# A change to a kernel

A Trainium2 kernel in raw Bass. Each change is traced through the code before it is run; then its result is given, and at the end why.

## The inputs

The reference program's inputs, by name, type and shape:

~~~text
x: float32 [32, 64, 256]
ctx_2048: float32 [32, 1601, 256]
L0_xattn_Wq: float32 [256, 2048]
L0_xattn_Wk: float32 [256, 512]
L0_xattn_Wv: float32 [256, 512]
L0_xattn_Wo: float32 [2048, 256]
L0_xattn_q_norm_w: float32 [128]
L0_xattn_k_norm_w: float32 [128]
L0_attn_w_f: float32 [256, 256]
L0_attn_w_i: float32 [256, 256]
L0_attn_w_v: float32 [256, 256]
L0_attn_w_q: float32 [256, 256]
L0_attn_w_ro: float32 [256, 256]
L0_attn_w_aux: float32 [256, 256]
L0_attn_w_up: float32 [256, 256]
L0_attn_w_gate: float32 [256, 256]
L0_attn_w_down: float32 [256, 256]
L0_attn_init_state: float32 [256]
L0_ffn_gate_w: float32 [64, 256]
L0_ffn_w_gate: float32 [64, 256, 128]
L0_ffn_w_up: float32 [64, 256, 128]
L0_ffn_w_down: float32 [64, 128, 256]
~~~

## The kernel

This version passes the check below. Parts that the changes do not touch are left out, as marked.

~~~python
import itertools
from contextlib import ExitStack
import concourse.bass as bass
from concourse import mybir
F32 = mybir.dt.float32
F32R = mybir.dt.float32r
ACT = mybir.ActivationFunctionType
ALU = mybir.AluOpType
AX_X = mybir.AxisListType.X
P = 128
LN_EPS = 1e-5
RMS_EPS = 1e-6
LOWEST = -3.0e38
def wait_from(eng, sem, count):
    if not isinstance(count, int) or count > 0:
        eng.wait_ge(sem, count)
# ... lines 17 to 20 left out
class Memory:
    def __init__(self, nc, ctx, stage):
        self.nc, self.ctx, self.stage = nc, ctx, stage
    def sbuf(self, name, shape, dtype=F32):
        return self.ctx.enter_context(self.nc.sbuf_tensor(f"{self.stage}_{name}", shape, dtype))
    def psum(self, name, shape, dtype=F32):
        return self.ctx.enter_context(self.nc.psum_tensor(f"{self.stage}_{name}", shape, dtype))
    def sem(self, name):
        return self.ctx.enter_context(self.nc.semaphore(f"{self.stage}_{name}"))
def query_stage(nc, d):
    B, S, D = d["x"].shape
    T = B * S
    NT = T // P
# ... lines 34 to 37 left out
    NH = d["Wq"].shape[1] // P
# ... lines 39 to 41 left out
    TPG = GT // P
    PPB = HQ * S // P
    with ExitStack() as ctx:
# ... lines 45 to 65 left out
        tp = [m.psum(f"tp{i}", [P, GT]) for i in range(2)]
        qp = [m.psum(f"qp{i}", [P, GT]) for i in range(2)]
        ssq = [m.psum(f"ssq{i}", [P, GB, PPB]) for i in range(2)]
# ... lines 69 to 134 left out
        def _(dve):
            def normalize(g):
                dve.wait_ge(rstd_ready, g + 1)
                for t in range(g * TPG, (g + 1) * TPG):
                    dve.tensor_scalar(xn[:, t], x_sb[:, t], mv[:, t, 0:1], rstd[:, t:t + 1],
                                      ALU.subtract, ALU.mult).then_inc(xn_ready, 1)
            for g in range(NG):
# ... lines 142 to 148 left out
                dve.tensor_scalar(var[:, g * TPG:(g + 1) * TPG], mv[:, g * TPG:(g + 1) * TPG, 1], LN_EPS, None,
                                  ALU.add).then_inc(var_ready, 1)
# ... lines 151 to 154 left out
            dve.tensor_tensor(wqk[:], norm_w[:, 0:1], norm_w[:, 1:2], ALU.mult).then_inc(wqk_ready, 1)
# ... lines 156 to 164 left out
            def mean_squares(g, k):
                dve.wait_ge(ssq_ready, g * BAT + (k + 1))
                dve.tensor_scalar(msq[:, bass.ds(g * GB, GB), k * PPB:(k + 1) * PPB], ssq[k % 2][:], 1.0 / P,
                                  RMS_EPS, ALU.mult, ALU.add).then_inc(msq_ready, 1)
            def group(g, first):
                for h in range(NH):
# ... lines 171 to 176 left out
                    dve.tensor_scalar(qw[:, k % 2, :, i], qp[h % 2][:].rearrange("p (b s) -> p b s", s=S),
                                      wqk[:, 0:1], None, ALU.mult).then_inc(qw_ready, 1)
# ... lines 179 to 205 left out
        def _(pe):
            pe.wait_ge(const_ready, 4)
            for n in range(XB):
# ... lines 209 to 212 left out
                for t in range(TPG):
                    last = pe.transpose(tp[n % 2][:, t * P:(t + 1) * P], xn[:, g * TPG + t, c * P:(c + 1) * P],
                                        ident[:])
                last.then_inc(tp_ready, 1)
            pe.wait_ge(lo_ready, XB)
            pe.wait_ge(w_split_lo, C)
            def squares(g, k):
                pe.wait_ge(sq_ready, g * NH + (k + 1) * HQ)
                wait_from(pe, msq_ready, g * BAT + (k - 1))
                for b in range(GB):
                    for j in range(PPB):
                        rows = sq[:, k % 2, b].rearrange("p h s -> p (h s)")[:, j * P:(j + 1) * P]
                        last = pe.matmul(ssq[k % 2][:, b, j:j + 1], rows, ones[:, 0:1], start=True, stop=True,
                                         skip_group_check=True)
                last.then_inc(ssq_ready, 1)
            def group(g, first):
                for h in range(NH):
                    if not (first and h < 2):
                        pe.wait_ge(qw_ready, g * NH + (h - 1))
                    tok = bass.ds(g * GT, GT)
                    n = 0
                    for w, xs in ((w_hi, xT_hi), (w_hi, xT_lo), (w_lo, xT_hi)):
                        for c in range(C):
                            last = pe.matmul(qp[h % 2][:], w[:, c, h * P:(h + 1) * P], xs[:, c, tok],
                                             start=n == 0, stop=n == 3 * C - 1)
                            n += 1
                    last.then_inc(q_ready, 1)
                    if h % HQ == 0 and h:
                        squares(g, h // HQ - 1)
                squares(g, BAT - 1)
            group(0, True)
            if NG > 1:
                with pe.Fori(1, NG) as g:
                    group(g, False)
def attention_stage(nc, d):
    B, S, D = d["x"].shape
    KEYS = d["keys"]
    C = D // P
    KH = d["Wk"].shape[1] // P
    NH = d["Wq"].shape[1] // P
    QPK = NH // KH
    ROWS = QPK * S
    QT = ROWS // P
    PAIRS = NH * S // P
    PADDED = d["ctxT"].shape[3]
    TILES = bounds(PADDED, P)
    NT = len(TILES)
    SLOTS = [list(range(i, min(i + 2, NT))) for i in range(0, NT, 2)]
    NS = len(SLOTS)
    GROUPS = [list(range(i, min(i + 4, NT))) for i in range(0, NT, 4)]
    NGR = len(GROUPS)
    NC = 4
    piece = (PADDED // NC) // 2 * 2
    ends = [PADDED - piece * (NC - 1 - i) for i in range(NC)]
    CHUNKS = list(zip([0] + ends[:-1], ends))
    NSC = QT * NC
    SCORES = {0: [(0, 0), (1, 0)], 1: [(0, 1), (0, 2)], 2: [(1, 1), (0, 3)], 3: [(1, 2), (1, 3)]}
    COMPLETE = {2: 0, 3: 1}
    HALVES = bounds(KEYS, KEYS // 2 + 1)
    EXPS = {3: (0, 0), 4: (1, 0), 5: (0, 1), 6: (1, 1)}
    NE = len(EXPS)
    TURNED = {0: (0, 1), 1: (0, 2), 2: (0, 3), 5: (1, 0)}
    ORDER = [c for s in sorted(SCORES) for c in SCORES[s]]
    assert NS == 7 and NGR == 4 and QT == 2 and KH == 4
    def at(b, h, off, per, more):
        return b * (KH * per) + ((h + off) * per + more)
    def moved(b, h, off):
        return b * (KH // 2 * 16) + ((h + off) // 2 * 16 + 16)
    with ExitStack() as ctx:
        m = Memory(nc, ctx, "attn")
        c_raw = m.sbuf("c_raw", [P, C, PADDED])
        c_hi = m.sbuf("c_hi", [P, C, PADDED], F32R)
        c_lo = m.sbuf("c_lo", [P, C, PADDED], F32R)
        w_raw = m.sbuf("w_raw", [P, C, KH, 2, P])
        w_hi = m.sbuf("w_hi", [P, C, KH, 2 * P], F32R)
        w_lo = m.sbuf("w_lo", [P, C, KH, 2 * P], F32R)
        k_raw = m.sbuf("k_raw", [P, NT, P])
        k_sq = m.sbuf("k_sq", [P, 4, P])
        k_ss = m.sbuf("k_ss", [P, NT])
        k_ms = m.sbuf("k_ms", [P, NT])
        k_r = m.sbuf("k_r", [P, NT])
        k_unit = m.sbuf("k_unit", [P, 4, P])
        kT_hi = m.sbuf("kT_hi", [P, 2, NT * P], F32R)
        kT_lo = m.sbuf("kT_lo", [P, 2, NT * P], F32R)
        v_hi = m.sbuf("v_hi", [P, 2, NT, P], F32R)
        v_lo = m.sbuf("v_lo", [P, 2, NT, P], F32R)
        q_raw = m.sbuf("q_raw", [P, KH, ROWS])
        q_hi = m.sbuf("q_hi", [P, KH, ROWS], F32R)
        q_lo = m.sbuf("q_lo", [P, KH, ROWS], F32R)
        rq = m.sbuf("rq", [P, B * PAIRS])
        rqb = m.sbuf("rqb", [P, PAIRS])
        probs = m.sbuf("probs", [P, 2, QT, KEYS])
        pT = m.sbuf("pT", [P, 2, 2, 2, ROWS], F32R)
        piece_max = m.sbuf("piece_max", [P, QT, NC])
        row_max = m.sbuf("row_max", [P, QT])
        shift = m.sbuf("shift", [P, QT])
        den_parts = m.sbuf("den_parts", [P, 2, QT, 2])
# ... lines 310 to 316 stand in the diff
        eps = m.sbuf("eps", [P, 4])
        s_ps = [m.psum(f"s{i}", [P, 512]) for i in range(2)]
# ... lines 319 to 325 stand in the diff
        w_lo_ready = m.sem("w_lo_ready")
        c_loaded = m.sem("c_loaded")
        c_hi_ready = m.sem("c_hi_ready")
        c_lo_ready = m.sem("c_lo_ready")
        q_loaded = m.sem("q_loaded")
        q_hi_ready = m.sem("q_hi_ready")
        q_lo_ready = m.sem("q_lo_ready")
        rqb_ready = m.sem("rqb_ready")
        kv_ready = m.sem("kv_ready")
        v_hi_ready = m.sem("v_hi_ready")
        k_copied = m.sem("k_copied")
        v_lo_ready = m.sem("v_lo_ready")
        k_squared = m.sem("k_squared")
        k_summed = m.sem("k_summed")
        k_mean = m.sem("k_mean")
        k_r_ready = m.sem("k_r_ready")
        k_unit_ready = m.sem("k_unit_ready")
        kT_ready = m.sem("kT_ready")
        kT_hi_ready = m.sem("kT_hi_ready")
        kT_lo_ready = m.sem("kT_lo_ready")
        s_ready = m.sem("s_ready")
        s_copied = m.sem("s_copied")
        max_ready = m.sem("max_ready")
        shift_ready = m.sem("shift_ready")
        exp_ready = m.sem("exp_ready")
        den_ready = m.sem("den_ready")
        rden_ready = m.sem("rden_ready")
        rden_stored = m.sem("rden_stored")
        rden_b_ready = [m.sem(f"rden_b_ready{i}") for i in range(2)]
        pT_ready = m.sem("pT_ready")
# ... lines 356 to 362 stand in the diff
        block = ctx.enter_context(nc.Block())
        def pipeline(eng, step):
            step(-1, KH - 1, False, False, True)
            step(0, 0, True, False, True)
            for h in range(1, KH):
                step(0, h, True, True, h < KH - 1 or B > 1)
            if B > 2:
                with eng.Fori(1, B - 1) as b:
                    for h in range(KH):
                        step(b, h, True, True, True)
            if B > 1:
                for h in range(KH):
                    step(B - 1, h, True, True, h < KH - 1)
            step(B, 0, False, True, False)
        def j_bank(b, h, j):
            return ((h + 1) % 2 * NS + j) % 2
        def turned(b, h, j):
            off, i = (-1, j + 1) if j + 1 < NS else (0, 0)
            return off, i, ((h + off) % 2 * NS + i) % 2
        def s_bank(h, n):
            return s_ps[n % 2]
        def keys_of(tile):
            return min(TILES[tile][1], KEYS) - TILES[tile][0]
        def width(tiles):
            return TILES[tiles[-1]][1] - TILES[tiles[0]][0]
        def queries_after(b, h, scores, split):
            if scores and h == 0 and not (isinstance(b, int) and b == 0):
                split(b, KH - 1)
            if scores and h > 0 and not (isinstance(b, int) and b == B - 1):
                split(b + 1, h - 1)
        @block.sync
        def _(sp):
            for c in range(C):
                for n, w in enumerate((d["Wk"], d["Wv"])):
                    sp.dma_start(w_raw[:, c, :, n], w[c * P:(c + 1) * P, :].rearrange("p (h e) -> p h e", e=P)
                                 ).then_inc(w_loaded, 16)
            sp.dma_start(rq[:], d["rq"]).then_inc(w_loaded, 16)
            WEIGHTS = 16 * (2 * C + 1)
            def load_context(b):
                wait_from(sp, c_hi_ready, b * NS)
                wait_from(sp, c_lo_ready, b * NS)
                waits_here(sp, passed)
                sp.dma_start(c_raw[:], d["ctxT"][bass.ds(b, 1)].rearrange("a c p k -> (a p) c k")
                             ).then_inc(c_loaded, 16)
            def load_queries(b):
                wait_from(sp, q_lo_ready, b * KH)
                waits_here(sp, passed)
                sp.dma_start(q_raw[:].rearrange("p h r -> p (h r)"),
                             d["qT"][bass.ds(b, 1)].rearrange("a p h s -> (a p) (h s)")).then_inc(q_loaded, 16)
            load_context(0)
            load_queries(0)
            def step(b, h, scores, values, project):
                if scores and not (isinstance(b, int) and b == B - 1):
                    if h == 0:
                        load_context(b + 1)
                    if h == 1:
                        load_queries(b + 1)
                if scores:
                    sp.wait_ge(rden_ready, at(b, h, 0, 1, 1))
                    waits_here(sp, passed)
                    with nc.allow_non_contiguous_dma("256 numbers, a column each of two"):
                        sp.dma_start(d["rden"][bass.ds(b * KH + h, 1)].rearrange("u q p -> p (u q)"),
                                     rden[:, h % 2]).then_inc(rden_stored, 16)
                    sp.wait_ge(rden_stored, at(b, h, 0, 16, 16))
                    waits_here(sp, passed)
                    wait_from(sp, o_ready, at(b, h, 0, 1, -1))
                    waits_here(sp, passed)
                    sp.dma_start(rden_b[:, h % 2], d["rden"][bass.ds(b * KH + h, 1)].rearrange(
                        "u q p -> u (q p)").broadcast_to([P, ROWS])).then_inc(rden_b_ready[h % 2], 16)
                if values:
                    store_output(b, h)
            def store_output(b, h):
                hh = (h - 1) % KH
                bb = b if h > 0 else b - 1
                sp.wait_ge(o_ready, at(b, h, -1, 1, 1))
                waits_here(sp, passed)
                sp.dma_start(d["oT"][bass.ds(bb, 1), :, hh * QPK:(hh + 1) * QPK, :].rearrange(
                    "a p h s -> (a p) (h s)"), oT[:, hh % 2]).then_inc(o_stored[hh % 2], 16)
            pipeline(sp, step)
            for stored in o_stored:
                sp.wait_ge(stored, 8 * KH * B)
        @block.gpsimd
        def _(pool):
# ... lines 446 to 452 left out
            def norms(b, h, g):
# ... lines 454 to 456 left out
                pool.wait_ge(k_copied, at(b, h, 1, NS, tiles[-1] // 2 + 1))
                wait_from(pool, k_summed, at(b, h, 1, NGR, g))
                pool.tensor_tensor(k_sq[:rows, 0:n], k_raw[:rows, sl], k_raw[:rows, sl], ALU.mult
                                   ).then_inc(k_squared, 1)
                pool.wait_ge(k_summed, at(b, h, 1, NGR, g + 1))
                pool.tensor_tensor(k_ms[:rows, sl], k_ss[:rows, sl], eps[:rows, 0:n], ALU.add
# ... lines 463 to 469 left out
                pool.tensor_tensor(k_unit[:rows, 0:n], k_raw[:rows, sl],
                                   k_r[:rows, sl].unsqueeze(2).broadcast_to([rows, n, P]), ALU.mult
# ... lines 472 to 475 left out
            def step(b, h, scores, values, project):
# ... lines 477 to 479 left out
                for j in range(NS):
# ... lines 481 to 485 left out
                queries_after(b, h, scores, split_queries)
            pipeline(pool, step)
        @block.scalar
        def _(act):
            act.wait_ge(w_loaded, 16 * (2 * C + 1))
            for c in range(C):
                act.activation(w_hi[:, c], w_raw[:, c].rearrange("p h n e -> p h (n e)"), ACT.Copy
                               ).then_inc(w_hi_ready, 1)
            def split_context(b, j):
                a, z = TILES[SLOTS[j][0]][0], TILES[SLOTS[j][-1]][1]
                act.wait_ge(c_loaded, b * 16 + 16)
                wait_from(act, kv_ready, at(b, 0, -1, NS, NS + j + 1) - NS)
                act.activation(c_hi[:, :, a:z], c_raw[:, :, a:z], ACT.Copy).then_inc(c_hi_ready, 1)
            def split_queries(b, h):
                act.wait_ge(q_loaded, b * 16 + 16)
                wait_from(act, s_ready, at(b, h, -KH + 1, NSC, 0))
                act.activation(q_hi[:, h], q_raw[:, h], ACT.Copy).then_inc(q_hi_ready, 1)
            def exponentials(b, h, q, half):
                a, z = HALVES[half]
                act.wait_ge(shift_ready, at(b, h, 0, QT, q + 1))
                act.activation(probs[:, h % 2, q, a:z], probs[:, h % 2, q, a:z], ACT.Exp, bias=shift[:, q:q + 1],
                               scale=rqb[:, h * QT + q:h * QT + q + 1],
                               accum_out=den_parts[:, h % 2, q, half:half + 1]).then_inc(exp_ready, 1)
            def step(b, h, scores, values, project):
                first = isinstance(b, int) and b < 0
                if first:
                    for hh in range(KH):
                        split_queries(0, hh)
                    for j in range(NS):
                        split_context(0, j)
                for j in range(NS):
                    if scores if j == NS - 1 else values:
                        off, i, bank = turned(b, h, j)
                        n = len(SLOTS[i])
                        rows = keys_of(SLOTS[i][0])
                        act.wait_ge(pT_ready, at(b, h, off, NS, i + 1))
                        wait_from(act, pv_done, at(b, h, off, NS, i - 1))
                        act.activation(pT[:rows, bank, 0:n, 0], pT_ps[bank][:rows, 0:n], ACT.Copy
                                       ).then_inc(pT_hi_ready, 1)
                    if scores and j in EXPS:
                        exponentials(b, h, *EXPS[j])
                    if j in TURNED and (scores if TURNED[j][0] == 0 else project):
                        off, g = TURNED[j]
                        w = width(GROUPS[g])
                        a = TILES[GROUPS[g][0]][0]
                        act.wait_ge(kT_ready, at(b, h, off, NGR, g + 1))
                        wait_from(act, s_ready, at(b, h, off - 1, NSC, 0))
                        act.activation(kT_hi[:, (h + off) % 2, a:a + w], kT_ps[:, 0:w], ACT.Copy
                                       ).then_inc(kT_hi_ready, 1)
                    if project:
                        n = len(SLOTS[j])
                        rows = width(SLOTS[j][:1])
                        sl = slice(SLOTS[j][0], SLOTS[j][-1] + 1)
                        act.wait_ge(kv_ready, at(b, h, 1, NS, j + 1))
                        wait_from(act, pv_done, at(b, h, -1, NS, j + 1))
                        act.activation(v_hi[:rows, (h + 1) % 2, sl], kv_ps[j_bank(b, h, j)][:rows, 0:n, P:2 * P],
                                       ACT.Copy).then_inc(v_hi_ready, 1)
                        wait_from(act, k_unit_ready, at(b, h, 0, NGR, SLOTS[j][-1] // 4 + 1))
                        act.activation(k_raw[:rows, sl], kv_ps[j_bank(b, h, j)][:rows, 0:n, 0:P], ACT.Copy
                                       ).then_inc(k_copied, 1)
                    if project and h == KH - 2 and not (isinstance(b, int) and b == B - 1) and not first:
                        split_context(b + 1, j)
                queries_after(b, h, scores, split_queries)
            pipeline(act, step)
        @block.vector
        def _(dve):
            for c in range(C):
                dve.wait_ge(w_hi_ready, c + 1)
                dve.tensor_tensor(w_lo[:, c], w_raw[:, c].rearrange("p h n e -> p h (n e)"), w_hi[:, c],
                                  ALU.subtract).then_inc(w_lo_ready, 1)
            dve.wait_ge(w_loaded, 16 * (2 * C + 1))
            def split_context(b, j):
                a, z = TILES[SLOTS[j][0]][0], TILES[SLOTS[j][-1]][1]
                dve.wait_ge(c_hi_ready, b * NS + (j + 1))
                dve.tensor_tensor(c_lo[:, :, a:z], c_raw[:, :, a:z], c_hi[:, :, a:z], ALU.subtract
                                  ).then_inc(c_lo_ready, 1)
            def sum_squares(b, h, off, g):
                tiles = GROUPS[g]
                n, rows = len(tiles), width(tiles[:1])
                sl = slice(tiles[0], tiles[-1] + 1)
# ... lines 566 to 577 stand in the diff
                dve.tensor_tensor(den[:, par], den_parts[:, par, :, 0], den_parts[:, par, :, 1],
                                  ALU.add).then_inc(den_ready, 1)
                dve.wait_ge(den_ready, at(b, h, -1, 1, 1))
                wait_from(dve, rden_stored, at(b, h, -1, 16, -16))
# ... lines 582 to 591 stand in the diff
                z = min(z, KEYS)
                dve.wait_ge(s_ready, at(b, h, 0, NSC, n + 1))
                if n == 0:
                    wait_from(dve, pT_ready, at(b, h, -1, NS, 0))
                    wait_from(dve, max_ready, at(b, h, 0, QT, 0))
                dve.tensor_scalar(probs[:, h % 2, q, a:z], s_bank(h, n)[:, 0:z - a], 1.0, LOWEST,
                                  ALU.mult, ALU.max, accum_out=piece_max[:, q, c:c + 1]
                                  ).then_inc(s_copied, 1)
            def step(b, h, scores, values, project):
                first = isinstance(b, int) and b < 0
                if first:
                    for j in range(NS):
                        split_context(0, j)
                for j in range(NS):
                    if scores and j == 0 and h == 0:
                        wait_from(dve, exp_ready, at(b, 0, 0, NE, 0))
                        dve.tensor_copy(rqb[:], rq[:, bass.ds(b * PAIRS, PAIRS)]).then_inc(rqb_ready, 1)
                    if scores if j == NS - 1 else values:
                        off, i, bank = turned(b, h, j)
                        n = len(SLOTS[i])
                        rows = keys_of(SLOTS[i][0])
                        dve.wait_ge(pT_hi_ready, at(b, h, off, NS, i + 1))
# ... lines 614 to 620 stand in the diff
                        off, g = TURNED[j]
                        w = width(GROUPS[g])
                        a = TILES[GROUPS[g][0]][0]
                        par = (h + off) % 2
                        dve.wait_ge(kT_hi_ready, at(b, h, off, NGR, g + 1))
                        dve.tensor_tensor(kT_lo[:, par, a:a + w], kT_ps[:, 0:w], kT_hi[:, par, a:a + w],
                                          ALU.subtract).then_inc(kT_lo_ready, 1)
                    if project:
                        n = len(SLOTS[j])
                        rows = width(SLOTS[j][:1])
                        sl = slice(SLOTS[j][0], SLOTS[j][-1] + 1)
                        dve.wait_ge(k_copied, at(b, h, 1, NS, j + 1))
                        dve.tensor_tensor(v_lo[:rows, (h + 1) % 2, sl], kv_ps[j_bank(b, h, j)][:rows, 0:n, P:2 * P],
                                          v_hi[:rows, (h + 1) % 2, sl], ALU.subtract).then_inc(v_lo_ready, 1)
                    if scores and j in SCORES:
                        copy_scores(b, h, *SCORES[j][1])
                    if scores and j in COMPLETE:
                        q = COMPLETE[j]
                        dve.wait_ge(s_copied, at(b, h, 0, NSC, 1 + max(i for i, c in enumerate(ORDER) if c[0] == q)))
                        dve.wait_ge(rqb_ready, b + 1)
                        dve.tensor_reduce(row_max[:, q:q + 1], piece_max[:, q], AX_X, ALU.max).then_inc(max_ready, 1)
                        dve.wait_ge(max_ready, at(b, h, 0, QT, q + 1))
                        wait_from(dve, exp_ready, at(b, h, 0, NE, 0))
                        dve.tensor_scalar(shift[:, q:q + 1], row_max[:, q:q + 1],
                                          rqb[:, h * QT + q:h * QT + q + 1], -1.0, ALU.mult, ALU.mult
                                          ).then_inc(shift_ready, 1)
                    if project and h == KH - 2 and not (isinstance(b, int) and b == B - 1) and not first:
                        split_context(b + 1, j)
                    if values and j == 0:
                        denominators(b, h)
                    if scores and j == 0:
# ... lines 652 to 659 stand in the diff
            pe.wait_ge(consts, 4)
            pe.wait_ge(w_lo_ready, C)
            def project_slot(b, h, j):
                hh = (h + 1) % KH
                bank = kv_ps[j_bank(b, h, j)]
                if hh == 0:
                    pe.wait_ge(c_lo_ready, (b + 1) * NS + (j + 1))
                wait_from(pe, v_lo_ready, at(b, h, 1, NS, j - 1))
                for i, t in enumerate(SLOTS[j]):
                    a, z = TILES[t]
                    n = 0
                    for cs, w in ((c_hi, w_hi), (c_hi, w_lo), (c_lo, w_hi)):
                        for c in range(C):
                            last = pe.matmul(bank[:z - a, i], cs[:, c, a:z], w[:, c, hh], start=n == 0,
                                             stop=n == 3 * C - 1)
                            n += 1
                last.then_inc(kv_ready, 1)
            def score_piece(b, h, q, c):
                n = ORDER.index((q, c))
                a, z = CHUNKS[c]
                groups = 1 + max(t for t in range(NT) if TILES[t][0] < z) // 4
                pe.wait_ge(kT_lo_ready, at(b, h, 0, NGR, groups))
                pe.wait_ge(q_lo_ready, at(b, h, 0, 1, 1))
                wait_from(pe, s_copied, at(b, h, 0, NSC, n - 1))
                for i, (x, y) in enumerate(((q_hi, kT_hi), (q_hi, kT_lo), (q_lo, kT_hi))):
                    last = pe.matmul(s_bank(h, n)[:, 0:z - a], x[:, h, q * P:(q + 1) * P], y[:, h % 2, a:z],
                                     start=i == 0, stop=i == 2)
                last.then_inc(s_ready, 1)
            def turn_keys(b, h, off, g):
                pe.wait_ge(k_unit_ready, at(b, h, off, NGR, g + 1))
                wait_from(pe, kT_lo_ready, at(b, h, off, NGR, g))
                for i, t in enumerate(GROUPS[g]):
                    a, z = TILES[t]
                    last = pe.transpose(kT_ps[:, i * P:i * P + z - a], k_unit[:z - a, i], ident[:z - a, :z - a])
                last.then_inc(kT_ready, 1)
            def turn_probs(b, h, j):
                off, slot, bank = turned(b, h, j)
                behind = TILES[SLOTS[slot][-1]][1] > HALVES[0][1]
                pe.wait_ge(exp_ready, at(b, h, off, NE, NE if behind else NE // 2))
                wait_from(pe, pT_lo_ready, at(b, h, off, NS, slot - 1))
                par = (h + off) % 2
                for i, t in enumerate(SLOTS[slot]):
                    a = TILES[t][0]
                    n = keys_of(t)
                    for q in range(QT):
                        last = pe.transpose(pT_ps[bank][:n, i, q * P:(q + 1) * P], probs[:, par, q, a:a + n],
                                            ident[:])
                last.then_inc(pT_ready, 1)
            def add_values(b, h, j):
                par = (h - 1) % 2
                bank = (par * NS + j) % 2
# ... lines 711 to 724 stand in the diff
                    if scores if j == NS - 1 else values:
                        turn_probs(b, h, j)
                    if scores and j in SCORES:
                        score_piece(b, h, *SCORES[j][0])
                    if j in TURNED and (scores if TURNED[j][0] == 0 else project):
                        turn_keys(b, h, *TURNED[j])
                    if values:
                        add_values(b, h, j)
                    if project:
                        project_slot(b, h, j)
                    if scores and j in SCORES:
                        score_piece(b, h, *SCORES[j][1])
            pipeline(pe, step)
def recurrent_stage(nc, d):
    B, S, D = d["x"].shape
    T = B * S
    C = D // P
    NH = d["Wo"].shape[0] // P
    GT = min(512, T)
    GB = GT // S
    NG = T // GT
    NT = GT // P
    BT = P // S
    E = d["experts"]
    TOP = d["top"]
    CAP = d["capacity"]
    SLOTS = E * CAP
    N_IN = 6
    with ExitStack() as ctx:
        m = Memory(nc, ctx, "rec")
        wo = m.sbuf("wo", [P, NH, D])
        w_in = m.sbuf("w_in", [P, N_IN, C, D])
        w_ro = m.sbuf("w_ro", [P, C, D])
        w_down = m.sbuf("w_down", [P, C, D])
        init = m.sbuf("init", [P, C])
        router = m.sbuf("router", [P, C, E])
        oT = m.sbuf("oT", [P, 2, NH, BT, S])
        x = m.sbuf("x", [P, NT, D])
        x1 = m.sbuf("x1", [P, NT, D])
        x2 = m.sbuf("x2", [P, NT, D])
        xn = m.sbuf("xn", [P, NT, D])
        xT = m.sbuf("xT", [P, C, GT])
        stats = m.sbuf("stats", [P, NT, 6])
        mv = m.sbuf("mv", [P, NT, 2])
        var = m.sbuf("var", [P, NT])
        rstd = m.sbuf("rstd", [P, NT])
        neg_half = m.sbuf("neg_half", [P, NT])
        f = m.sbuf("f", [P, C, GT])
        g_ = m.sbuf("g", [P, C, GT])
        sv = m.sbuf("sv", [P, C, GT])
        states = m.sbuf("states", [P, C, GT])
        z = m.sbuf("z", [P, C, GT])
        sz = m.sbuf("sz", [P, C, GT])
        mlp = m.sbuf("mlp", [P, C, GT])
        ident = m.sbuf("ident", [P, P])
        before = m.sbuf("before", [P, P])
        ones = m.sbuf("ones", [P, P])
        slot_base = m.sbuf("slot_base", [P, E])
        top_logit = m.sbuf("top_logit", [P, NT])
        expd = m.sbuf("expd", [P, NT, E])
        esum = m.sbuf("esum", [P, NT])
        resum = m.sbuf("resum", [P, NT])
        probs = m.sbuf("probs", [P, NT, E])
        top8 = m.sbuf("top8", [P, NT, 8])
        rest = m.sbuf("rest", [P, NT, E])
        chosen = m.sbuf("chosen", [P, NT, E])
        taken = m.sbuf("taken", [P, E])
        tmp = m.sbuf("tmp", [P, NT, E])
        kept = m.sbuf("kept", [P, NT, E])
        code = m.sbuf("code", [P, NT, E])
        code8 = m.sbuf("code8", [P, NT, TOP])
        same = m.sbuf("same", [P, NT, TOP, E])
        place = m.sbuf("place", [P, NT, TOP], mybir.dt.int32)
        pair = m.sbuf("pair", [P, NT, TOP, 2])
        token = m.sbuf("token", [P, NT])
        zero = m.sbuf("zero", [P, NT * D])
        empty = m.sbuf("empty", [P, E, 2])
        y_ps = [m.psum(f"y{i}", [P, 512]) for i in range(2)]
        in_ps = [m.psum(f"in{i}", [P, GT]) for i in range(3)]
        t_ps = m.psum("t", [P, GT])
        l_ps = m.psum("l", [P, NT, E])
        n_ps = m.psum("n", [P, NT, E])
# ... lines 807 to 847 left out
        BY_ACT = [n for n, (w, _) in enumerate(FILLS) if w in (W_F, W_I, W_V, W_GATE)]
        BY_DVE = [n for n, (w, _) in enumerate(FILLS) if w in (W_V, W_GATE, W_UP)]
# ... lines 850 to 857 left out
        def _(sp):
# ... lines 859 to 863 left out
            def load_output(g, t):
                wait_from(sp, y_ready, g * NT + (t - 1))
                waits_here(sp, passed)
                for b in range(BT):
                    sp.dma_start(oT[:, t % 2, :, b], d["oT"][bass.ds(g * GB + t * BT + b, 1)].rearrange(
# ... lines 869 to 977 left out
        def _(dve):
            def add_output(g, t):
                dve.wait_ge(x_loaded, g * 16 + 16)
                dve.wait_ge(y_ready, g * NT + (t + 1))
                dve.tensor_tensor(x1[:, t], y_ps[t % 2][:, 0:D], x[:, t], ALU.add).then_inc(x1_ready, 1)
# ... lines 983 to 991 left out
            def norm(g, k):
# ... lines 993 to 997 left out
                dve.tensor_scalar(var[:], mv[:, :, 1], LN_EPS, None, ALU.add).then_inc(var_ready, 1)
# ... lines 999 to 1004 left out
                for t in range(NT):
                    dve.tensor_scalar(xn[:, t], src[:, t], mv[:, t, 0:1], rstd[:, t:t + 1],
                                      ALU.subtract, ALU.mult).then_inc(xn_ready, 1)
            def encode_places(g):
                link = linked(place_step, g * PLACE_STEPS)
                dve.wait_ge(counted, g * NT + NT)
                link(dve.scalar_tensor_tensor(out=tmp[:], in0=n_ps[:], scalar=float(-E),
                                              in1=slot_base[:].unsqueeze(1).broadcast_to([P, NT, E]),
                                              op0=ALU.mult, op1=ALU.add),
                     dve.scalar_tensor_tensor(out=kept[:], in0=n_ps[:], scalar=float(CAP), in1=chosen[:],
                                              op0=ALU.is_lt, op1=ALU.mult))
                link(dve.tensor_tensor(code[:], tmp[:], kept[:], ALU.mult))
# ... lines 1017 to 1019 left out
            def find_weights(g):
                link = linked(place_step, g * PLACE_STEPS + 3 + NT)
                link(dve.tensor_scalar(place[:], code8[:], -1.0, float(SLOTS), ALU.mult, ALU.add),
# ... lines 1023 to 1026 left out
            def pair_weights(g):
                link = linked(place_step, g * PLACE_STEPS + 5 + 2 * NT)
                link(*[dve.tensor_tensor(same[:, t], same[:, t],
                                         probs[:, t].unsqueeze(1).broadcast_to([P, TOP, E]), ALU.mult)
                       for t in range(NT)])
                for t in range(NT):
                    dve.tensor_reduce(pair[:, t, :, 0], same[:, t], AX_X, ALU.add).then_inc(pair_ready, 1)
                for t in range(NT):
                    link(dve.tensor_tensor(taken[:], taken[:], chosen[:, t], ALU.add))
                link(dve.tensor_scalar(token[:], token[:], float(GT), None, ALU.add))
            def body(g, more):
# ... lines 1038 to 1041 left out
                for c in range(C):
                    n = c * 3 + 2
                    dve.wait_ge(act_in, g * len(BY_ACT) + (n + 1))
                    dve.tensor_tensor(sv[:, c], in_ps[n % 3][:], sv[:, c], ALU.mult).then_inc(read_by_dve, 1)
                    dve.wait_ge(read_by_dve, g * len(BY_DVE) + (c + 1))
                    dve.tensor_tensor(g_[:, c], g_[:, c], sv[:, c], ALU.mult).then_inc(gated, 1)
# ... lines 1048 to 1050 left out
                    link(dve.scalar_tensor_tensor(out=gs, in0=fs, scalar=init[:, c:c + 1], in1=gs,
                                                  op0=ALU.mult, op1=ALU.add))
                    link(dve.memset(fs, 0.0))
                    link(dve.tensor_tensor_scan(states[:, c], f[:, c], g_[:, c], 0.0, ALU.mult, ALU.add))
                    if later and c == 0:
                        find_weights(g - 1)
                for c in range(C):
                    n = 3 * C + 2 * c
                    dve.wait_ge(act_in, g * len(BY_ACT) + (3 * C + c + 1))
                    dve.tensor_tensor(sv[:, c], in_ps[n % 3][:], sv[:, c], ALU.mult).then_inc(read_by_dve, 1)
                    dve.wait_ge(read_by_dve, g * len(BY_DVE) + (C + 2 * c + 1))
                    dve.wait_ge(in_ready, g * NF + (n + 2))
                    dve.tensor_tensor(mlp[:, c], in_ps[(n + 1) % 3][:], sv[:, c], ALU.mult
                                      ).then_inc(read_by_dve, 1)
                for c in range(C):
                    n = 5 * C + c
                    dve.wait_ge(in_ready, g * NF + (n + 1))
                    dve.tensor_tensor(z[:, c], in_ps[n % 3][:], states[:, c], ALU.mult).then_inc(z_ready, 1)
                for c in range(C):
                    dve.wait_ge(sz_ready, g * C + (c + 1))
                    dve.tensor_tensor(sz[:, c], z[:, c], sz[:, c], ALU.mult).then_inc(mixed, 1)
# ... lines 1072 to 1074 left out
                for t in range(NT):
                    dve.wait_ge(out_ready, g * NT + (t + 1))
                    dve.tensor_tensor(x2[:, t], in_ps[t % 3][:, 0:D], x1[:, t], ALU.add).then_inc(x2_ready, 1)
# ... lines 1078 to 1087 left out
                dve.tensor_scalar(top_logit[:], top_logit[:], -1.0, None, ALU.mult).then_inc(top_ready, 1)
                dve.wait_ge(exp_ready, g * NT + NT)
                link(dve.reciprocal(resum[:], esum[:]))
                link(dve.tensor_tensor(probs[:], expd[:], resum[:].unsqueeze(2).broadcast_to([P, NT, E]), ALU.mult))
# ... lines 1092 to 1110 left out
        def _(pe):
            pe.wait_ge(wo_loaded, 16)
            pe.wait_ge(consts, 12)
            def turn(g, k):
                pe.wait_ge(xn_ready, g * (2 * NT) + (k + 1) * NT)
                for c in range(C):
                    wait_from(pe, xT_ready, g * (2 * C) + (k * C + c))
                    for t in range(NT):
                        last = pe.transpose(t_ps[:, t * P:(t + 1) * P], xn[:, t, c * P:(c + 1) * P], ident[:])
                    last.then_inc(turned, 1)
                pe.wait_ge(xT_ready, g * (2 * C) + (k + 1) * C)
            def project_output(g, t):
                pe.wait_ge(o_loaded[t % 2], g * (NT // 2 * BT * 16) + BT * 16 * (t // 2 + 1))
                wait_from(pe, x1_ready, g * NT + (t - 1))
                for h in range(NH):
                    last = pe.matmul(y_ps[t % 2][:, 0:D], oT[:, t % 2, h].rearrange("p b s -> p (b s)"), wo[:, h],
                                     start=h == 0, stop=h == NH - 1)
                last.then_inc(y_ready, 1)
            def body(g, more):
                turn(g, 0)
                for n, (w, c) in enumerate(FILLS):
# ... lines 1132 to 1139 left out
                    for i in range(C):
                        last = pe.matmul(in_ps[n % 3][:], w_in[:, w, i, c * P:(c + 1) * P], xT[:, i], start=i == 0,
                                         stop=i == C - 1)
                    last.then_inc(in_ready, 1)
# ... lines 1144 to 1147 left out
                for t in range(NT):
# ... lines 1149 to 1151 left out
                    for a, w in ((sz, w_ro), (mlp, w_down)):
                        for c in range(C):
                            last = pe.matmul(in_ps[t % 3][:, 0:D], a[:, c, t * P:(t + 1) * P], w[:, c], start=n == 0,
                                             stop=n == 2 * C - 1)
                            n += 1
                    last.then_inc(out_ready, 1)
# ... lines 1158 to 1161 left out
                for t in range(NT):
                    for c in range(C):
                        last = pe.matmul(l_ps[:, t], xT[:, c, t * P:(t + 1) * P], router[:, c], start=c == 0,
                                         stop=c == C - 1)
                    last.then_inc(logits, 1)
# ... lines 1167 to 1178 left out
def expert_stage(nc, d):
    B, S, D = d["x"].shape
# ... lines 1181 to 1183 left out
    NT = T // P
# ... lines 1185 to 1189 left out
    with ExitStack() as ctx:
# ... lines 1191 to 1207 left out
        t_ps = [m.psum(f"t{i}", [P, C, P]) for i in range(2)]
        gu_ps = [m.psum(f"gu{i}", [P, 2, P]) for i in range(2)]
        y_ps = [m.psum(f"y{i}", [P, D]) for i in range(2)]
# ... lines 1211 to 1238 left out
        def _(sp):
            sp.dma_start(pairs[:], d["slots"].rearrange("(p e) w -> p e w", e=E)).then_inc(pairs_loaded, 16)
            def body(i, last):
# ... lines 1242 to 1263 left out
        def _(pool):
# ... lines 1265 to 1280 left out
            def body(i, last):
                for k in range(U):
                    if not (last and k + AHEAD >= U):
# ... lines 1284 to 1287 left out
                    pool.indirect_dma_start(out=d[f"sum{k % 2}"],
                                            out_offset=bass.IndirectOffsetOnAxis(ap=rows[:, k:k + 1], axis=0),
                                            in_=yw[:, k], in_offset=None, bounds_check=last_row,
                                            oob_is_err=True, compute_op=ALU.add).then_inc(added[k % 2], 16)
            experts(pool, body)
        @block.scalar
        def _(act):
# ... lines 1295 to 1301 left out
            def body(i, last):
                for k in range(U):
                    if not (last and k + 2 >= U):
                        columns(i + (k + 2) // U, (k + 2) % U)
                    if not (last and k + 1 >= U):
# ... lines 1307 to 1317 left out
        def _(dve):
# ... lines 1319 to 1321 left out
            def body(i, last):
                for k in range(U):
                    dve.wait_ge(sig_ready, i * U + (k + 1))
                    dve.tensor_tensor(gate[:, k % 2], gu_ps[k % 2][:, 0], sig[:, k % 2], ALU.mult
                                      ).then_inc(gate_ready, 1)
                    dve.wait_ge(gate_ready, i * U + (k + 1))
                    dve.tensor_tensor(hid[:, k % 2], gu_ps[k % 2][:, 1], gate[:, k % 2], ALU.mult
                                      ).then_inc(hid_ready, 1)
            experts(dve, body)
            for c in range(PIECES):
                dve.wait_ge(sums_loaded[c], 32)
                sl = slice(c * NP, (c + 1) * NP)
                dve.tensor_tensor(total[:, sl], sums[:, 0, sl], sums[:, 1, sl], ALU.add).then_inc(total_ready, 1)
        @block.tensor
        def _(pe):
            pe.wait_ge(consts, 2)
            def turn(i, k):
                pe.wait_ge(gathered[k], i * 16 + 16)
                wait_from(pe, xT_ready, i * U + (k - 1))
                for c in range(C):
                    last = pe.transpose(t_ps[k % 2][:, c], xg[:, k, c * P:(c + 1) * P], ident[:])
                last.then_inc(turned, 1)
            def gate_up(i, k):
# ... lines 1345 to 1347 left out
                for n, w in enumerate((wg, wu)):
                    for c in range(C):
                        last = pe.matmul(gu_ps[k % 2][:, n], w[:, k, c], xT[:, k % 2, c], start=c == 0,
                                         stop=c == C - 1)
                last.then_inc(gu_ready, 1)
# ... lines 1353 to 1359 left out
            def body(i, last):
                for k in range(U):
                    if not (last and k + 2 >= U):
                        turn(i + (k + 2) // U, (k + 2) % U)
                    if not (last and k + 1 >= U):
# ... lines 1365 to 1367 left out
def perceiver_layer(nc, d):
    B, S, D = d["x"].shape
    T = B * S
    experts, top, capacity = d["routerT"].shape[1], 8, P
    NH = d["Wq"].shape[1] // P
# ... lines 1373 to 1375 left out
    d = dict(d, experts=experts, top=top, capacity=capacity,
             qT=scratch("qT", (B, P, NH, S)), rq=scratch("rq", (P, B * NH * S // P)),
             rden=scratch("rden", (B * KH, NH // KH * S // P, P)), oT=scratch("oT", (B, P, NH, S)),
# ... lines 1379 to 1384 left out
def kernel(**inputs):
# ... lines 1386 to 1390 left out
    B, K, D = context.shape
# ... lines 1392 to 1414 left out
~~~

## The check

Each version is built for the chip and then run in the instruction-level simulator with its race detector on. The run must end, and the outputs must be finite and agree with the reference within bounds. A version can fail by a data race, a semaphore race, a deadlock, NaN or inf, wrong values, a read of memory that it has not written, or a refusal by the build. The simulator fills memory that was never written with NaN and refuses most reads of bytes that still belong to an earlier tile. The race detector takes semaphore waits and drains, with what follows from them, as order. Queue order serves between TensorE's matmuls and transposes, except in the row-tile case below; on another engine it does not order a compute instruction's write after an earlier compute instruction's read, whatever the distance. It also counts as data races, when nothing orders them, two engines on one PSUM bank and 32-partition quadrant, reads included; two matmuls from different row tiles of one tiling mode into one bank and quadrant; and two Pool instructions in which different Q7 cores both read or both write the same 16 partitions, the cores being counted from each operand's start partition. A wait on an engine's compute instruction covers its earlier compute instructions. Most reads of SBUF or PSUM bytes last written under another tensor's name are refused, padding included.

## Change 1, to the kernel above

~~~diff
--- before.py
+++ after.py
@@ -310,7 +310,6 @@
         den = m.sbuf("den", [P, 2, QT])
         rden = m.sbuf("rden", [P, 2, QT])
         rden_b = m.sbuf("rden_b", [P, 2, ROWS])
-        half_sum = m.sbuf("half_sum", [P, ROWS])
         oT = m.sbuf("oT", [P, 2, ROWS])
         ident = m.sbuf("ident", [P, P])
         neg_half = m.sbuf("neg_half", [P, 4])
@@ -319,7 +318,7 @@
         kv_ps = [m.psum(f"kv{i}", [P, 2, 2 * P]) for i in range(2)]
         pT_ps = [m.psum(f"pT{i}", [P, 2, ROWS]) for i in range(2)]
         kT_ps = m.psum("kT_ps", [P, 4 * P])
-        o_ps = m.psum("o_ps", [P, 2, ROWS])
+        o_ps = m.psum("o_ps", [P, ROWS])
         consts = m.sem("consts")
         w_loaded = m.sem("w_loaded")
         w_hi_ready = m.sem("w_hi_ready")
@@ -356,7 +355,6 @@
         pT_hi_ready = m.sem("pT_hi_ready")
         pT_lo_ready = m.sem("pT_lo_ready")
         pv_done = m.sem("pv_done")
-        half_ready = m.sem("half_ready")
         o_ready = m.sem("o_ready")
         o_stored = [m.sem(f"o_stored{i}") for i in range(2)]
         passed = m.sem("passed")
@@ -566,12 +564,6 @@
                 dve.wait_ge(k_squared, at(b, h, off, NGR, g + 1))
                 wait_from(dve, k_mean, at(b, h, off - 1, NGR, g + 1))
                 dve.tensor_reduce(k_ss[:rows, sl], k_sq[:rows, 0:n], AX_X, ALU.add).then_inc(k_summed, 1)
-            def add_halves(b, h):
-                dve.wait_ge(pv_done, at(b, h, -1, NS, NS))
-                wait_from(dve, o_ready, at(b, h, -1, 1, 0))
-                dve.tensor_copy(half_sum[:], o_ps[:, 0]).then_inc(half_ready, 1)
-                dve.wait_ge(half_ready, at(b, h, -1, 2, 1))
-                dve.tensor_tensor(half_sum[:], o_ps[:, 1], half_sum[:], ALU.add).then_inc(half_ready, 1)
             def denominators(b, h):
                 par = (h - 1) % 2
                 dve.wait_ge(exp_ready, at(b, h, -1, NE, NE))
@@ -582,10 +574,10 @@
                 dve.reciprocal(rden[:, par], den[:, par]).then_inc(rden_ready, 1)
             def output(b, h):
                 par = (h - 1) % 2
-                dve.wait_ge(half_ready, at(b, h, -1, 2, 2))
+                dve.wait_ge(pv_done, at(b, h, -1, NS, NS))
                 dve.wait_ge(rden_b_ready[par], moved(b, h, -1))
                 wait_from(dve, o_stored[par], moved(b, h, -3))
-                dve.tensor_tensor(oT[:, par], half_sum[:], rden_b[:, par], ALU.mult).then_inc(o_ready, 1)
+                dve.tensor_tensor(oT[:, par], o_ps[:], rden_b[:, par], ALU.mult).then_inc(o_ready, 1)
             def copy_scores(b, h, q, c):
                 n = ORDER.index((q, c))
                 a, z = CHUNKS[c]
@@ -614,7 +606,7 @@
                         dve.tensor_tensor(pT[:rows, bank, 0:n, 1], pT_ps[bank][:rows, 0:n], pT[:rows, bank, 0:n, 0],
                                           ALU.subtract).then_inc(pT_lo_ready, 1)
                     if values and j == NS - 1:
-                        add_halves(b, h)
+                        output(b, h)
                     if scores and j in SCORES:
                         copy_scores(b, h, *SCORES[j][0])
                     if j in TURNED and (scores if TURNED[j][0] == 0 else project):
@@ -652,8 +644,6 @@
                         sum_squares(b, h, 0, 3)
                     if project and j in (2, 4, 6):
                         sum_squares(b, h, 1, (j - 2) // 2)
-                    if values and j == NS - 1:
-                        output(b, h)
             pipeline(dve, step)
         @block.tensor
         def _(pe):
@@ -711,14 +701,12 @@
                 pe.wait_ge(pT_lo_ready, at(b, h, -1, NS, j + 1))
                 pe.wait_ge(v_lo_ready, at(b, h, -1, NS, j + 1))
                 if j == 0:
-                    wait_from(pe, half_ready, at(b, h, -1, 2, 0))
+                    wait_from(pe, o_ready, at(b, h, -1, 1, 0))
                 for i, t in enumerate(SLOTS[j]):
                     n = keys_of(t)
-                    pe.matmul(o_ps[:].rearrange("p a r -> p (a r)"), v_hi[:n, par, t],
-                              pT[:n, bank, i].rearrange("p a r -> p (a r)"), start=t == 0, stop=False,
-                              skip_group_check=True)
-                    last = pe.matmul(o_ps[:, 0], v_lo[:n, par, t], pT[:n, bank, i, 0], start=False,
-                                     stop=t == NT - 1, skip_group_check=True)
+                    for n3, (v, low) in enumerate(((v_hi, 0), (v_hi, 1), (v_lo, 0))):
+                        last = pe.matmul(o_ps[:], v[:n, par, t], pT[:n, bank, i, low], start=t == 0 and n3 == 0,
+                                         stop=t == NT - 1 and n3 == 2)
                 last.then_inc(pv_done, 1)
             def step(b, h, scores, values, project):
                 for j in range(NS):
~~~

### Trace

1. Hunks in diff order.
 - SBUF `half_sum` is dropped.
 - PSUM `o_ps` goes from `[P, 2, ROWS]` to `[P, ROWS]`.
 - Semaphore `half_ready` is dropped.
 - `add_halves` (two DVE instructions, four waits) is dropped.
 - `output` waits on `pv_done` and reads `o_ps` directly.
 - `output` is called where `add_halves` stood, early in j = 6, and no longer at the end of j = 6.
 - PE's j = 0 wait moves from `half_ready` to `o_ready`.
 - Two matmuls per tile (512 and 256 columns) become three of 256 columns, without `skip_group_check`.

2. Space. QT = 2 gives ROWS = 256, so `o_ps` shrinks from 2 KiB to 1 KiB per partition. The s, kv and pT pairs take six 2 KiB banks and `kT_ps` a seventh; `o_ps` is allocated last, in the eighth. Its 1 KiB output lies within one bank and shares it with no printed tensor. SBUF only shrinks.

3. Accumulation. For t = 0 the order is `v_hi`·low 0 (start), `v_hi`·low 1, `v_lo`·low 0; every later tile adds three, and stop falls on t = NT-1, n3 = 2. The output is 128 partitions by 256 columns each time. The Trainium skill's PSUM page says `first_mm` clears the bits of the bank over the written quadrants and that later matmuls without it add. Does another matmul put a start into that bank between slots? `turn_probs`, `score_piece`, `turn_keys` and `project_slot` write `pT_ps`, `s_ps`, `kT_ps` and `kv_ps` only. The sum is v_hi·(hi + lo) + v_lo·hi, the same as the two old halves added.

4. Is the lost `skip_group_check` a problem? The group stays open over seven slots, but it has one output region, one start and one stop, and the groups interleaved with it are in other banks. The old form had a 512-column start closed by a 256-column stop, a mismatch the new form does not have. No printed line conflicts.

5. Operands. `v[:n, par, t]` is [n, 128] and `pT[:n, bank, i, low]` is [n, 256], both F32R, rows from partition 0. Writers are ACT (low 0, `v_hi`) and DVE (low 1, `v_lo`), and the waits on `pT_lo_ready` and `v_lo_ready` stay. `output` has one PSUM input and one SBUF input on DVE, which is legal.

6. Does PE overwrite `o_ps` before it is read? In step (0,1), `at(0,1,-1,1,0)` = 0, so no wait. In step (0,2) it is 1: head 0's `output` must be complete before head 1's start. In step (b,0) it is 4b-1, heads up to 4b-2, and the head being added is 4b-1. Each wait names exactly the previous reader, so the bank collision between PE and DVE is closed too.

7. Does `output` read complete sums? In step (0,1) `pv_done` must reach 7, in step (b,0) 28b. `last.then_inc(pv_done, 1)` runs once per slot, seven per head. The count is exact.

8. Can the earlier `output` deadlock? It now waits for `rden_b_ready[par]` before v_lo of j = 6. For head h-1 that DMA is issued in SP step h-1, after `rden_ready`, raised by `denominators(b, h)` at j = 0 of the same DVE step, and after `o_ready` ≥ h-2, meaning outputs through head h-3. SP's earlier stores need output h-3 or older. `load_context(b+1)` at step (b,0) needs the splits of batch b, made in step (b-1, 2); `load_queries(b+1)` needs the query splits placed through step (b,0). None needs v_lo slot 6 or a later output.

9. The PE side of the same cycle: `add_values(b,h,6)` comes before `project_slot(b,h,6)`. The preceding `project_slot(b,h,5)` wants v_lo through slot 4 − 1 = 3 by index, i.e. count j-1 = 4, done in DVE j = 3. pT lo for slot 6 is made at DVE j = 5, and slot 0 of head h at j = 6 before `output`. PE reaches `pv_done` = 7 without DVE passing `output`. Final step (B,0): no scores, `denominators` at j = 0, SP step (B-1,3) sends the row, `output` follows. No cycle.

10. Removed waits. DVE's self-waits on `half_ready` covered its earlier instructions twice per head. Does a write after read on DVE lose its order?
 - `row_max`: the reduce of head h follows the shift read of h-1. `denominators` at j = 0 waits for all exps of h-1, which waited on `shift_ready`.
 - `piece_max`: waits `max_ready` at n == 0.
 - `rqb`: waits for all earlier exps, hence the earlier shifts.
 - `den[par]`: rewritten in step h for head h-1; the reciprocal of head h-3 read it. `output` in step h-1 waits on `rden_b_ready` of head h-2, whose DMA followed SP's wait on `rden_ready` of h-2, which covers h-3.
 - `rden`: the `rden_stored` wait stays.
 - `k_ss`: the `k_mean` wait stays.
 - `probs`: the `pT_ready` wait stays.
 All hold without `half_ready`.

11. `oT[:, par]` is rewritten after `moved(b, h, -3)`: head h-3 stored, same parity. `rden_b[h % 2]` is rewritten by SP after `o_ready` ≥ h-1, covering the read for h-2. Moving `output` earlier means `o_ready` no longer covers v_lo and `sum_squares` of j = 6, but its waiters (SP for `rden_b` and `oT`, PE for `o_ps`) touch neither. `o_ready` is still raised by DVE alone, so no second incrementer meets its waits.

12. Weighing: the riskiest new access is DVE's direct read of `o_ps` against PE's next start. It is closed by `wait_from(pe, o_ready, at(b, h, -1, 1, 0))` and the `pv_done` wait. The group check is the only residual doubt. The forecast is a pass, with less overlap at j = 0.

Verdict before the run: it passes the check (chance of passing: 90 in 100).

### Result

The version passed the check.

## Why change 1 passed

A near version was refused by the build:

~~~text
AssertionError: tensor_tensor: in0 and in1 cannot both be in PSUM; an instruction reads at most one non-scalar input from PSUM (copy one to SBUF first)
  line 655, in _: pipeline(dve, step)
  line 368, in pipeline: step(0, h, True, True, h < KH - 1 or B > 1)
  line 615, in step: add_halves(b, h)
  line 572, in add_halves: dve.tensor_tensor(whole[:], o_ps[:, 0], o_ps[:, 1], ALU.add).then_inc(whole_ready, 1)
~~~

From that version to this one (the hunks that bear on the fault; 4 others are left out):

~~~diff
--- before.py
+++ after.py
@@ -320,5 +319,5 @@
         pT_ps = [m.psum(f"pT{i}", [P, 2, ROWS]) for i in range(2)]
         kT_ps = m.psum("kT_ps", [P, 4 * P])
-        o_ps = m.psum("o_ps", [P, 2, ROWS])
+        o_ps = m.psum("o_ps", [P, ROWS])
         consts = m.sem("consts")
         w_loaded = m.sem("w_loaded")
@@ -567,8 +565,4 @@
                 wait_from(dve, k_mean, at(b, h, off - 1, NGR, g + 1))
                 dve.tensor_reduce(k_ss[:rows, sl], k_sq[:rows, 0:n], AX_X, ALU.add).then_inc(k_summed, 1)
-            def add_halves(b, h):
-                dve.wait_ge(pv_done, at(b, h, -1, NS, NS))
-                wait_from(dve, o_ready, at(b, h, -1, 1, 0))
-                dve.tensor_tensor(whole[:], o_ps[:, 0], o_ps[:, 1], ALU.add).then_inc(whole_ready, 1)
             def denominators(b, h):
                 par = (h - 1) % 2
@@ -581,8 +575,8 @@
             def output(b, h):
                 par = (h - 1) % 2
-                dve.wait_ge(whole_ready, at(b, h, -1, 1, 1))
+                dve.wait_ge(pv_done, at(b, h, -1, NS, NS))
                 dve.wait_ge(rden_b_ready[par], moved(b, h, -1))
                 wait_from(dve, o_stored[par], moved(b, h, -3))
-                dve.tensor_tensor(oT[:, par], whole[:], rden_b[:, par], ALU.mult).then_inc(o_ready, 1)
+                dve.tensor_tensor(oT[:, par], o_ps[:], rden_b[:, par], ALU.mult).then_inc(o_ready, 1)
             def copy_scores(b, h, q, c):
                 n = ORDER.index((q, c))
@@ -710,12 +702,10 @@
                 pe.wait_ge(v_lo_ready, at(b, h, -1, NS, j + 1))
                 if j == 0:
-                    wait_from(pe, whole_ready, at(b, h, -1, 1, 0))
+                    wait_from(pe, o_ready, at(b, h, -1, 1, 0))
                 for i, t in enumerate(SLOTS[j]):
                     n = keys_of(t)
-                    pe.matmul(o_ps[:].rearrange("p a r -> p (a r)"), v_hi[:n, par, t],
-                              pT[:n, bank, i].rearrange("p a r -> p (a r)"), start=t == 0, stop=False,
-                              skip_group_check=True)
-                    last = pe.matmul(o_ps[:, 0], v_lo[:n, par, t], pT[:n, bank, i, 0], start=False,
-                                     stop=t == NT - 1, skip_group_check=True)
+                    for n3, (v, low) in enumerate(((v_hi, 0), (v_hi, 1), (v_lo, 0))):
+                        last = pe.matmul(o_ps[:], v[:n, par, t], pT[:n, bank, i, low], start=t == 0 and n3 == 0,
+                                         stop=t == NT - 1 and n3 == 2)
                 last.then_inc(pv_done, 1)
             def step(b, h, scores, values, project):
~~~

The halves of the attention output have to be joined somewhere, and that join is where the change could most easily break. The near version joined them on DVE with `dve.tensor_tensor(whole[:], o_ps[:, 0], o_ps[:, 1], ALU.add)`. Both inputs lie in PSUM, and the build refused it: "in0 and in1 cannot both be in PSUM". That rule comes from the message. The Trainium skill's PSUM page agrees: a VectorE instruction takes at most one tensor input from PSUM, and on trn2 a second one is read as zeros with no error.

The passing version removes the join. `o_ps` becomes `[P, ROWS]`, and the three products `((v_hi, 0), (v_hi, 1), (v_lo, 0))` accumulate into it on TensorE, with `start=t == 0 and n3 == 0` once per head. DVE then runs `dve.tensor_tensor(oT[:, par], o_ps[:], rden_b[:, par], ALU.mult)`, with one input in PSUM and one in SBUF.

This makes `output` the last reader of the bank. `dve.wait_ge(pv_done, at(b, h, -1, NS, NS))` makes it wait for all seven slots of the head. `wait_from(pe, o_ready, at(b, h, -1, 1, 0))` holds the next head's start until the previous head has been read. The simulator pass agrees with this order; no chip run is printed.

The trace in hindsight. The forecast was right. Step 5 decided it with "`output` has one PSUM input and one SBUF input on DVE", which is the property the near version lacked; steps 3, 6 and 7 close the accumulation and the order around `o_ps`.

Step 1 is false in "two DVE instructions, four waits": the removed `add_halves` holds three waits, on `pv_done`, `o_ready` and `half_ready`. The other `half_ready` waits stand in `output` and on PE.

The doubt left by steps 4 and 12, whether the group passes without `skip_group_check`, is settled for this version: it passed. Step 10's line on `k_ss` rests partly on left-out Pool lines, since no printed line increments `k_mean`. Step 11 goes too far in "touch neither": PE's `add_values` does read `v_lo`, but under its own wait on `v_lo_ready`, so nothing there rests on `o_ready`.

To carry over. When a change moves the joining of partial sums between TensorE and DVE, count the PSUM tensor inputs of each DVE instruction that reads them. Then check that the new last reader waits for the whole accumulation and that the next start waits for that reader.
